# A change to a kernel

A Trainium2 kernel in raw Bass. Each change is traced through the code before it is run; then its result is given, and at the end why.

## The inputs

From the reference program:

~~~python
kernel_name = 'mk_flamingo_gated_d1_seqx_r4_f37d0c'
~~~

The reference program's inputs, by name, type and shape:

~~~text
x: float32 [32, 128, 256]
ctx_1024: float32 [32, 128, 256]
g_xattn: float32 [1]
g_ffn: float32 [1]
L0_xattn_w_q: float32 [256, 256]
L0_xattn_b_q: float32 [256]
L0_xattn_w_k: float32 [256, 256]
L0_xattn_b_k: float32 [256]
L0_xattn_w_v: float32 [256, 256]
L0_xattn_b_v: float32 [256]
L0_xattn_w_o: float32 [256, 256]
L0_xattn_b_o: float32 [256]
L0_ffn_W1: float32 [8, 256, 1024]
L0_ffn_b1: float32 [8, 1024]
L0_ffn_W2: float32 [8, 1024, 256]
L0_ffn_b2: float32 [8, 256]
L0_ffn_Wr: float32 [256, 8]
L0_ffn_br: float32 [8]
~~~

## The kernel

This version passes the check below. Parts that the changes do not touch are left out, as marked.

~~~python
import concourse.bass as bass
from concourse import mybir
from contextlib import ExitStack
F32 = mybir.dt.float32
F16 = mybir.dt.float16
BF16 = mybir.dt.bfloat16
I32 = mybir.dt.int32
ALU = mybir.AluOpType
ACT = mybir.ActivationFunctionType
AX = mybir.AxisListType.X
P = 128
B, S, D = 32, 128, 256
T = B * S
HEADS, DK = 16, 16
KC = D // P
H = 1024
HC = H // P
E = 8
GT = 2
NG = B // GT
PAIRS = HEADS // 2
VA = DK + 1
WIDE = 6
MANY = 8
PRODUCTS = ((0, 0), (0, 1), (1, 0), (0, 2), (2, 0), (1, 1))
STACK = len(PRODUCTS) * DK
QUADS = 4 * GT
EPS = 1e-5
MASKED = 1e30
SPAN = 4
STEP = 2.0 ** 31
FUTURE = 2.0 ** 28
TILE = 2 * P
REG = T + TILE
ROW = D + E + 8
MAIN_TILES = (2 * T + E * (TILE - 1)) // TILE
ALL_TILES = E * T // TILE
EARLY = 4
RING = 8
X_SCALE = 1024.0
LOADS = 2 * KC + 1
OFF_BIG = 1.0e6
def padding(eng, env, experts):
    eng.wait_ge(env["pad_rows_ready"], 1)
    for e in experts:
        place = eng.value_load(env["padplace"][0:1, e:e + 1], min_val=0, max_val=E * REG)
        eng.dma_start(env["xs_dram"][bass.ds(place, TILE), :].rearrange("(h p) r -> p h r", h=2),
                      env["padrow"][:, :].unsqueeze(1).to_broadcast([P, 2, ROW])).then_inc(env["pads_in"], 16)
def load_rows(sp, env, where, xh, j):
    row = sp.value_load(where, min_val=0, max_val=E * REG)
    rows = env["xs_dram"][bass.ds(row, TILE), :]
    for part in range(2):
        for k in range(KC):
            at = (part * D + k * P) // 2
            sp.dma_start(xh[:, part, k, :], rows[:, at:at + P // 2].bitcast(F16),
                         transpose=True).then_inc(env["row_in"][j], 16)
    sp.dma_start(env["gates"][j][:, :, :], rows[:, D:].rearrange("(h p) r -> p h r", h=2)
                 ).then_inc(env["row_in"][j], 16)
def load_weights(sp, wts, w_dram, e, done):
    for layer in range(2):
        sp.dma_start(wts[:, e, 4096 * layer:4096 * (layer + 1)], w_dram[e, layer]).then_inc(done, 16)
class Links:
    def __init__(self, eng, sem):
        self.eng, self.sem, self.k = eng, sem, 0
    def __call__(self, ins):
        self.k += 1
        ins.then_inc(self.sem, 1)
        self.eng.wait_ge(self.sem, self.k)
    def later(self, ins):
        self.k += 1
        ins.then_inc(self.sem, 1)
    def wait(self):
        self.eng.wait_ge(self.sem, self.k)
    def restart(self):
        if self.k:
            self.eng.sem_clear(self.sem)
        self.k = 0
def there(g):
    return 0 <= g < NG if isinstance(g, int) else True
def bass_flamingo(nc, x, ctx_in, g_xattn, g_ffn, w_q, b_q, w_k, b_k, w_v, b_v, w_o, b_o,
                  W1, b1, W2, b2, Wr, br, out):
    xs_dram = nc.dram_tensor("token_rows", [E * REG + TILE, ROW], F32, kind="Internal").ap()
    w_dram = nc.dram_tensor("split_weights", [E, 2, P, 2 * 2048], F16, kind="Internal").ap()
    with ExitStack() as stack:
        def sb(name, shape, dt=F32):
            return stack.enter_context(nc.sbuf_tensor(name, shape, dt))
        def sem(name):
            return stack.enter_context(nc.semaphore(name))
        wts = sb("wts", [P, E, 4 * 2048], F16)
# ... lines 90 to 116 left out
        padrow = sb("padrow", [P, ROW])
# ... lines 118 to 124 left out
        most = sb("most", [P, 1])
        mostint = sb("mostint", [1, 1], I32)
        tile_no = sb("tile_no", [1, MAIN_TILES])
        past = sb("past", [1, MAIN_TILES, E])
        te, ts = sb("te", [1, MAIN_TILES]), sb("ts", [1, MAIN_TILES])
        tile_no_int = te[:, :].bitcast(I32)
        tile_expert, tile_row = sb("tile_expert", [1, ALL_TILES], I32), sb("tile_row", [1, ALL_TILES], I32)
        numbers_made, pad_rows_ready, table_ready = sem("numbers_made"), sem("pad_rows_ready"), sem("table_ready")
        b1_sums, b1_total, most_ready, most_total = sem("b1_sums"), sem("b1_total"), sem("most_ready"), sem("most_total")
        scales_ready, weights_in, pads_in = sem("scales_ready"), sem("weights_in"), sem("pads_in")
        rows_placed, ties_in, row_in = sem("rows_placed"), sem("ties_in"), [sem(f"row_in{i}") for i in range(RING)]
        first_xh = [sb(f"xh{i}", [P, 2, KC, TILE], F16) for i in range(2)]
        gates = [sb(f"gates{i}", [P, 2, ROW - D]) for i in range(RING)]
        bank = [stack.enter_context(nc.psum_tensor(f"bank{i}", [P, 512], F32)) for i in range(8)]
        MOSTS, B1SUM = bank[3][0:1, 0:P], bank[4][:, 0:E]
        env = dict(locals())
        attention_and_routing(nc, env)
        experts(nc, env)
def attention_and_routing(nc, env):
# ... lines 144 to 146 left out
     b1t, stage, split, all_slots, wts, tile_no_int, numbers_made, weights_in) = (env[k] for k in (
         "x", "ctx_in", "g_xattn", "g_ffn", "w_q", "b_q", "w_k", "b_k", "w_v", "b_v", "w_o", "b_o",
         "W1", "b1", "W2", "Wr", "br", "out", "xs_dram", "w_dram", "bank", "qst", "kst", "qfull", "kfull", "ident",
         "negident", "qsteps", "ksteps", "earlier", "ones16", "rank1", "rank0", "ones8", "region0",
         "base", "mostsel", "tgx", "tgf", "gates_in", "power", "wscale", "wsquares", "padrow",
         "b1t", "stage", "split", "all_slots", "wts", "tile_no_int", "numbers_made", "weights_in"))
    with ExitStack() as stack:
        def sb(name, shape, dt=F32):
            return stack.enter_context(nc.sbuf_tensor(name, shape, dt))
        def sem(name):
            return stack.enter_context(nc.semaphore(name))
# ... lines 158 to 168 left out
        q_rest, k_rest = (sb(name, [P, 2, GT * P]) for name in ("q_rest", "k_rest"))
        va = [sb(f"va{i}", [P, GT, HEADS, VA]) for i in range(2)]
        rowmax = [sb(f"rowmax{i}", [P, 4], BF16) for i in range(2)]
        cover = [env["first_xh"][i // 2][:, i % 2, :, :].rearrange("p k t -> p (k t)").bitcast(BF16)
                 .rearrange("p (a k) -> p a k", a=4) for i in range(4)]
        probs = [sb(f"probs{i}", [P, 4, P]) for i in range(4)]
        rden = sb("rden", [P, HEADS])
# ... lines 176 to 196 left out
        BT = bank[0]
        PJA, PJB = bank[1], bank[2]
        SB = [bank[3], bank[4]]
        TB = [bank[5], bank[6]]
        OB = bank[7]
        ALLSUM = PJA[:, GT * MANY * E:GT * MANY * E + 4]
        consts = sem("consts")
        first_params, params = sem("first_params"), sem("params")
# ... lines 205 to 249 left out
        def free_bt(pe, g, k):
            w = bt_before(g, k)
            if w:
                pe.wait_ge(*w)
        def loop_over_groups(eng, it):
            turn = 2 * EARLY
            def written_out(lo, hi):
                for g in range(lo, hi):
                    it(g, g % 2, g // 2, g < turn, g - 1 < turn)
# ... lines 259 to 267 left out
        def half_of(e, layer, part, stays, c):
            if stays:
                at = 4096 * layer + 2048 * part
                return wts[:, bass.ds(e, 1), at + c.start:at + c.stop].rearrange("p a n -> p (a n)")
            return split[layer][:, part, c]
        def arrived(eng, sems, g, par, dmas=1, ok=True):
            if ok:
                eng.wait_ge(sems[par], (g - par) * (8 * dmas) + 16 * dmas)
        def settled(eng):
            eng.sem_inc(waits_taken, 1)
        def when(eng, ok, s, value):
            if ok:
                eng.wait_ge(s, value)
        with nc.Block() as block:
            @block.sync
            def _(sp):
                def load(dst, src, done=params):
                    sp.dma_start(dst, src).then_inc(done, 16)
                def group_rows(a, g):
                    return a[bass.ds(g * (GT * P), GT * P), :].rearrange("(b p) d -> p b d", p=P)
                def it(g, par, half, stays, stayed):
# ... lines 289 to 308 left out
                    if isinstance(g, int) and g == -2:
# ... lines 310 to 328 left out
                                             steps[STACK:P, :].unsqueeze(1).to_broadcast([P - STACK, HEADS * GT, P])
                                             ).then_inc(steps_placed, 16)
                        load(out[T:T + P, :], padrow[:, 0:D])
                        for half in range(2):
                            at = E * REG + half * P
                            load(xs_dram[at:at + P, :], padrow[:, :])
                    if there(g + 1):
                        for w, src, st, made, dst_ready in (
                                (1, keys, kst, (k_first, k_second, keys_ready), kst_ready),
# ... lines 338 to 362 left out
                    settled(sp)
                    arrived(sp, w_stored, NG - 2 + i - 2 * EARLY, i)
                    settled(sp)
                sp.wait_ge(params, 16 * 10)
                sp.wait_ge(env["table_ready"], 1)
                sp.wait_ge(env["pads_in"], 16 * E)
                sp.wait_ge(env["rows_placed"], 1)
                for j in range(2):
                    load_rows(sp, env, env["tile_row"][0:1, j:j + 1], env["first_xh"][j], j)
            @block.gpsimd
            def _(pool):
# ... lines 374 to 389 left out
                pool.iota(ints[:, 1, :], pattern=[[1, 8]], base=1, channel_multiplier=0).then_inc(consts, 1)
                pool.iota(ints[:, 2, :], pattern=[[REG, 8]], base=0, channel_multiplier=0).then_inc(consts, 1)
                for i in range(2):
                    pool.iota(pay[i][:, :, D + E:D + E + 1].bitcast(I32), pattern=[[P, GT], [0, 1]],
# ... lines 394 to 407 left out
                def it(g, par, half, stays, stayed):
                    for n in range(QUADS):
                        if n in (1, 5) and there(g - 1):
                            b = n // 4
                            pool.wait_ge(var2_ready, (g - 1) * GT + b + 1)
                            pool.tensor_tensor(rs2[:, b:b + 1], mv2[:, b, 1:2], power[:, 0:1],
                                               ALU.pow).then_inc(rstd2_ready, 1)
                        if n in (3, 7) and there(g - 1):
                            b = n // 4
                            pool.wait_ge(row_high, (g - 1) * GT + b + 1)
                            settled(pool)
                            pool.tensor_tensor(split_row[1 - par][b][:, D:2 * D], x2n[b], split_row[1 - par][b][:, 0:D],
                                               ALU.subtract).then_inc(row_low, 1)
                        if n == 2 and there(g):
                            arrived(pool, x_loaded, g, par)
                            when(pool, there(g - 2), x2_ready, (g - 1) * GT)
                            pool.wait_ge(bias_ready, 1)
                            pool.tensor_tensor(xb[par][:, :, :], xin[par][:, :, :],
                                               bo_all[:, :].unsqueeze(1).to_broadcast([P, GT, D]),
                                               ALU.add).then_inc(xb_ready, 1)
                        if there(g):
                            pool.wait_ge(max_ready, g * QUADS + n + 1)
                            settled(pool)
                            when(pool, n >= 4 or there(g - 1), st_psum, g * QUADS + n - 3)
                            settled(pool)
                            pool.affine_select(out=cover[n % 4][:, :, :],
                                               in_=rowmax[n % 2][:, :].unsqueeze(2).to_broadcast([P, 4, P]),
                                               compare_op=ALU.is_ge, fill=MASKED, base=0, pattern=[[0, 4], [-1, P]],
                                               channel_multiplier=1).then_inc(cover_ready, 1)
                        if n in (3, 4, 6, 7) and there(g - 2):
                            b, r = divmod((3, 4, 6, 7).index(n), 2)
                            if n == 3:
                                pool.wait_ge(slots_ready, g - 1)
                                settled(pool)
                            if r == 0:
                                pool.wait_ge(row_low, (g - 2) * GT + b + 1)
                                settled(pool)
                            pool.indirect_dma_start(
                                out=xs_dram[:, :],
                                out_offset=bass.IndirectOffsetOnAxis(ap=slots[par][:, b, r:r + 1], axis=0),
                                in_=pay[par][:, b, :], in_offset=None,
                                bounds_check=E * REG - 1, oob_is_err=False).then_inc(scattered[b][par], 16)
                        if n == 7 and there(g + 2):
                            pool.wait_ge(var1_ready, g + 3)
                            when(pool, there(g + 1), xn_ready, g + 2)
                            pool.tensor_tensor(rs1[:, :], mv1[:, :, 1], power[:, 0:GT],
                                               ALU.pow).then_inc(rstd1_ready, 1)
# ... lines 455 to 479 left out
            def _(act):
                def first_part(g, g1, par, n):
                    w, dst, ps, psum, done, restacked = (
                        (1, keys, k_psum, PJB, k_first, kst_ready) if n == 1 else
                        (0, queries, q_psum, PJA, q_first, qst_ready))
                    act.wait_ge(ps, g1 + 1)
                    arrived(act, restacked, g, par, 6, there(g))
                    for odd in range(2):
                        last = act.activation(dst[:, 0, odd, :], psum[:, 256 * odd:256 * odd + 256],
                                              ACT.Identity, bias=bqk[:, w, odd:odd + 1])
                    last.then_inc(done, 1)
                def it(g, par, half, stays, stayed):
                    g1, p1 = g + 1, 1 - par
                    for n in range(QUADS):
                        if isinstance(g, int) and g == -1 and n == 1:
                            act.wait_ge(first_params, 16 * 6)
                        if isinstance(g, int) and g == -1 and n == 2:
                            act.wait_ge(params, 16 * 10)
                            act.activation(tgx[:, :], gates_in[:, 0:1], ACT.Tanh).then_inc(tanh_ready, 1)
                            act.activation(tgf[:, :], gates_in[:, 1:2], ACT.Tanh).then_inc(tanh_ready, 1)
                        if n == 1 and there(g1):
                            first_part(g, g1, par, n)
                        q, pg = (QUADS + n - 2, g - 1) if n < 2 else (n - 2, g)
                        if there(pg):
# ... lines 504 to 506 left out
                            act.activation(probs[q % 4][:, :, :].rearrange("p a q -> p (a q)"), TB[q % 2][:, :],
                                           ACT.Exp, scale=float(DK) ** -0.5).then_inc(exp_ready, 1)
                        if n == 0 and there(g1):
                            act.wait_ge(cT_psum, g1 + 1)
                            when(act, there(g), v_psum, g + 1)
                            act.activation(cT[:, :, :].rearrange("p k t -> p (k t)"), BT[:, :],
                                           ACT.Copy).then_inc(cT_ready, 1)
                        if n == 0 and there(g - 2):
                            act.wait_ge(shifted_ready, g - 1)
# ... lines 516 to 577 left out
                def variance(src, bn_, mv, done):
                    step(dve.bn_stats(bn_, src))
                    step(dve.bn_aggr(mv, bn_))
                    dve.tensor_scalar(mv[:, 1:2], mv[:, 1:2], EPS, X_SCALE ** -2, ALU.add, ALU.mult).then_inc(done, 1)
# ... lines 582 to 594 left out
                def third(g1, p1, n):
                    dst, left, second, done, restacked = (
                        (keys, k_rest, k_second, keys_ready, kst_ready) if n == 2 else
                        (queries, q_rest, q_second, queries_ready, qst_ready))
                    dve.wait_ge(second, g1 + 1)
                    arrived(dve, restacked, g1 - 1, 1 - p1, 6, there(g1 - 1))
                    dve.tensor_tensor(dst[:, 2, :, :], left[:, :, :], dst[:, 1, :, :], ALU.subtract).then_inc(done, 1)
                def normalise(g, b):
                    t = g * GT + b
                    dve.wait_ge(pv_psum, (t + 1) * 4)
                    when(dve, there(g - 1), aoT_psum, t - 1)
                    o = OB[:, 0:HEADS * VA].rearrange("p (h v) -> p h v", h=HEADS)
                    step(dve.reciprocal(rden[:, :], o[:, :, DK]))
                    dve.tensor_tensor(ao[b][:, :, :], o[:, :, 0:DK],
                                      rden[:, :].unsqueeze(2).to_broadcast([P, HEADS, DK]),
                                      ALU.mult).then_inc(ao_ready, 1)
                def residual(g, b, psum, i):
                    t = g * GT + b
                    dve.wait_ge(o_psum, t + 1)
                    dve.wait_ge(xb_ready, g + 1)
                    arrived(dve, x2_stored, g - 2, i, 1, there(g - 2))
                    dve.scalar_tensor_tensor(out=x2[i][:, b, :], in0=psum[:, 0:D], scalar=tgx[:, 0:1],
                                             in1=xb[i][:, b, :], op0=ALU.mult, op1=ALU.add).then_inc(x2_ready, 1)
                    dve.wait_ge(x2_ready, t + 1)
                    variance(x2[i][:, b, :], bn[:, b, :], mv2[:, b, :], var2_ready)
                def norm2(g, b, i):
                    dve.wait_ge(rstd2_ready, g * GT + b + 1)
                    when(dve, there(g - 1), row_low, g * GT - 1 + b)
                    when(dve, there(g - 1), x2T_psum, g * GT - 1 + b)
                    dve.tensor_scalar(x2n[b], x2[i][:, b, :], mv2[:, b, 0:1], rs2[:, b:b + 1],
                                      ALU.subtract, ALU.mult).then_inc(xn2_ready, 1)
                def over_ranks(a):
                    return a.unsqueeze(2).to_broadcast([P, GT, 8, E])
# ... lines 628 to 766 left out
            def _(pe):
                pe.wait_ge(dve_consts, 1)
                def transposes(parts, done):
                    for i, (src, n) in enumerate(parts):
                        last = pe.transpose(BT[:, i * P:(i + 1) * P], src, ident[:, :])
                    last.then_inc(done, 1)
                def product(psum, lhsT, rhs):
                    for k in range(KC):
                        last = pe.matmul(psum, lhsT(k), rhs(k), start=k == 0, stop=k == KC - 1)
                    return last
                def it(g, par, half, stays, stayed):
                    g1, p1 = g + 1, 1 - par
                    for n in range(QUADS):
# ... lines 780 to 842 left out
                            transposes([(cin[p1][:, b, k * P:(k + 1) * P], 0) for k in range(KC) for b in range(GT)],
                                       cT_psum)
                        if isinstance(g, int) and g == 0 and n == 0:
                            pe.wait_ge(params, 16 * 10)
                        if n == 0 and there(g - 1):
                            pe.wait_ge(aoT_ready, (g - 1) * GT + 1)
                            pe.wait_ge(w_read, g)
# ... lines 850 to 909 left out
def rows_of_tiles(dve, step, env, lo, hi):
    n = hi - lo
    small, tile_no = env["small"], env["tile_no"][:, 0:n]
    past, te, ts = env["past"][:, 0:n, :], env["te"][:, 0:n], env["ts"][:, 0:n]
    tile_expert, tile_row = env["tile_expert"][:, lo:hi], env["tile_row"][:, lo:hi]
    def by_tile(a):
        return a.unsqueeze(1).to_broadcast([1, n, E])
    step(dve.tensor_tensor(past, tile_no.unsqueeze(2).to_broadcast([1, n, E]), by_tile(small[0:1, 5, :]), ALU.is_ge))
    step(dve.tensor_reduce(te, past, AX, ALU.add))
    step(dve.tensor_tensor(past, past, by_tile(small[0:1, 3, :]), ALU.mult))
    step.later(dve.tensor_scalar(tile_expert, te, float(E - 1), None, ALU.min))
    step(dve.tensor_reduce(ts, past, AX, ALU.add))
    step(dve.tensor_tensor(ts, tile_no, ts, ALU.subtract))
    step.later(dve.tensor_scalar(te, te, float(REG), None, ALU.mult))
    step(dve.tensor_scalar(ts, ts, float(TILE), None, ALU.mult))
    step(dve.tensor_tensor(ts, ts, te, ALU.add))
    step(dve.tensor_scalar(tile_row, ts, float(E * REG), None, ALU.min))
# ... lines 927 to 932 left out
         "tile_no_int", "tile_no", "numbers_made",
# ... lines 934 to 957 left out
    step(dve.scalar_tensor_tensor(out=small[:, 0, :], in0=wsquares[:, 0, :], scalar=256.0,
                                  in1=B1SUM, op0=ALU.mult, op1=ALU.add))
# ... lines 960 to 968 left out
def experts(nc, env):
    (out, b2, xs_dram, w_dram, bank, wts, ident, region0, base, mostsel, wscale, wsquares, padrow,
     b1t, all_slots, gscale, hscale, yscale, mostint, tile_no, tile_expert, tile_row, weights_in, first_xh, gates) = (
# ... lines 972 to 975 left out
    with ExitStack() as stack:
        def sb(name, shape, dt=F32):
            return stack.enter_context(nc.sbuf_tensor(name, shape, dt))
        def sem(name):
            return stack.enter_context(nc.semaphore(name))
        b2_all = sb("b2_all", [P, E, D])
        xh = first_xh + [sb(f"xh{i}", [P, 2, KC, TILE], F16) for i in range(2, RING)]
        hf = sb("hf", [P, HC, TILE])
        hh = [sb(f"hh{i}", [P, 2, HC, TILE], F16) for i in range(2)]
        yb = [sb(f"yb{i}", [P, 2, D]) for i in range(2)]
        yg = [sb(f"yg{i}", [P, 2, D]) for i in range(2)]
        HB = bank[1:5]
        YB = [bank[5], bank[6]]
        b2_in = sem("b2_in")
        row_in = env["row_in"]
        added = [sem(f"added{i}") for i in range(2)]
        h_psum, gelu_ready, split_ready = sem("h_psum"), sem("gelu_ready"), sem("split_ready")
        y_psum, yb_ready, yg_ready = sem("y_psum"), sem("yb_ready"), sem("yg_ready")
        rest_ready = sem("rest_ready")
        dve_steps, pool_steps, waits_taken = sem("dve_steps"), sem("pool_steps"), sem("waits_taken")
        def settled(eng):
            eng.sem_inc(waits_taken, 1)
        def pipeline(eng, it, lo, hi):
            def peeled(a, b):
                for i in range(a, b):
                    it(i, i % RING, lambda k, i=i: lo <= i + k < hi)
            first = -(-(lo + 1) // RING) * RING if hi > MAIN_TILES else hi
            rounds = (hi - 3 - first) // RING if hi > MAIN_TILES else 0
            peeled(lo - 2, first)
            if rounds:
                with eng.Fori(0, rounds) as u:
                    for m in range(RING):
                        it(u * RING + (first + m), m, lambda k: True)
            peeled(first + RING * rounds, hi)
        def all_tiles(eng, it):
            pipeline(eng, it, 0, MAIN_TILES)
            ties = eng.value_load(mostint[0:1, 0:1], min_val=0, max_val=E)
            with eng.If(ties > 2):
                eng.wait_ge(rest_ready, 1)
                pipeline(eng, it, MAIN_TILES, ALL_TILES)
        def when(eng, ok, s, value):
            if ok:
                eng.wait_ge(s, value)
        def before(i, n):
            return i >= n if isinstance(i, int) else True
        def expert_of(eng, i):
            return eng.value_load(tile_expert[0:1, bass.ds(i, 1)], min_val=0, max_val=E - 1)
        def added_value(i):
            return i * 16 + 16
        with nc.Block() as block:
            @block.sync
            def _(sp):
                def it(i, m, there):
                    if there(2) and not (isinstance(i, int) and i < 0):
                        j = i + 2
                        when(sp, before(j, RING), added[1], added_value(j - RING))
                        settled(sp)
                        load_rows(sp, env, tile_row[0:1, bass.ds(j, 1)], xh[(m + 2) % RING], (m + 2) % RING)
                    if isinstance(i, int) and i == -1:
                        sp.dma_start(b2_all[:, :, :].rearrange("p e d -> p (e d)"), b2.partition_broadcast(P)).then_inc(b2_in, 16)
                    if isinstance(i, int) and -1 <= i <= 1:
                        for e in {-1: (EARLY,), 0: (EARLY + 1,), 1: range(EARLY + 2, E)}[i]:
                            sp.wait_ge(weights_in, 16 * 2 * e)
                            load_weights(sp, wts, w_dram, e, weights_in)
                all_tiles(sp, it)
                sp.wait_ge(weights_in, 16 * 2 * E)
                sp.wait_ge(b2_in, 16)
            @block.gpsimd
            def _(pool):
                def it(i, m, there):
                    if there(0):
                        for half in range(2):
                            pool.wait_ge(yg_ready, i * 2 + half + 1)
                            when(pool, half == 1 or before(i, 1), added[1 - half],
                                 added_value(i if half == 1 else i - 1))
                            settled(pool)
                            numbers = gates[m][:, half, E:E + 1].bitcast(I32)
                            pool.indirect_dma_start(
                                out=out[:, :], out_offset=bass.IndirectOffsetOnAxis(ap=numbers, axis=0),
                                in_=yg[m % 2][:, half, :], in_offset=None, compute_op=ALU.add
                                ).then_inc(added[half], 16)
                def last(tiles):
                    for half in range(2):
                        pool.wait_ge(added[half], added_value(tiles - 1))
                pipeline(pool, it, 0, MAIN_TILES)
                last(MAIN_TILES)
                ties = pool.value_load(mostint[0:1, 0:1], min_val=0, max_val=E)
                with pool.If(ties > 2):
                    pipeline(pool, it, MAIN_TILES, ALL_TILES)
                    last(ALL_TILES)
            @block.scalar
            def _(act):
                def it(i, m, there):
                    if there(1):
                        e = expert_of(act, i + 1)
                        for quarter in range(4):
                            act.wait_ge(h_psum, (i + 1) * 4 + quarter + 1)
                            when(act, before(i + 1, 1), split_ready, i * 4 + quarter + 1)
                            for c in (2 * quarter, 2 * quarter + 1):
                                last = act.activation(
                                    hf[:, c, :], HB[quarter][:, c % 2 * TILE:(c % 2 + 1) * TILE],
                                    ACT.Gelu, bias=b1t[:, bass.ds(e, 1), c], scale=gscale[:, bass.ds(e, 1)])
                            last.then_inc(gelu_ready, 1)
                    if there(0):
                        e = expert_of(act, i)
                        act.wait_ge(yb_ready, i + 1)
                        when(act, before(i, 2), added[1], added_value(i - 2))
                        for half in range(2):
                            act.activation(yg[m % 2][:, half, :], yb[m % 2][:, half, :], ACT.Copy,
                                           scale=gates[m][:, half, bass.ds(e, 1)]).then_inc(yg_ready, 1)
                all_tiles(act, it)
            @block.vector
            def _(dve):
                step = Links(dve, dve_steps)
                def it(i, m, there):
                    if there(1):
                        e = expert_of(dve, i + 1)
                        b = (m + 1) % 2
                        for quarter in range(4):
                            c = slice(2 * quarter, 2 * quarter + 2)
                            dve.wait_ge(gelu_ready, (i + 1) * 4 + quarter + 1)
                            when(dve, quarter == 0 and before(i + 1, 2), y_psum, i)
                            high = hh[b][:, 0, c, :].rearrange("p c t -> p (c t)")
                            full = hf[:, c, :].rearrange("p c t -> p (c t)")
                            step(dve.tensor_scalar(high, full, hscale[:, bass.ds(e, 1)], None, ALU.mult))
                            dve.scalar_tensor_tensor(out=hh[b][:, 1, c, :].rearrange("p c t -> p (c t)"), in0=full,
                                                     scalar=hscale[:, bass.ds(e, 1)], in1=high,
                                                     op0=ALU.mult, op1=ALU.subtract).then_inc(split_ready, 1)
                    if there(0):
                        e = expert_of(dve, i)
                        if isinstance(i, int) and i == 0:
                            dve.wait_ge(b2_in, 16)
                        dve.wait_ge(y_psum, i + 1)
                        when(dve, before(i, 2), yg_ready, (i - 1) * 2)
                        dve.scalar_tensor_tensor(out=yb[m % 2][:, :, :],
                                                 in0=YB[m % 2][:, :].rearrange("p (h d) -> p h d", h=2),
                                                 scalar=yscale[:, bass.ds(e, 1)],
                                                 in1=b2_all[:, bass.ds(e, 1), :].to_broadcast([P, 2, D]),
                                                 op0=ALU.mult, op1=ALU.add).then_inc(yb_ready, 1)
                    settled(dve)
                    step.restart()
                settled(dve)
                step.restart()
                pipeline(dve, it, 0, MAIN_TILES)
                ties = dve.value_load(mostint[0:1, 0:1], min_val=0, max_val=E)
                with dve.If(ties > 2):
                    for lo in range(MAIN_TILES, ALL_TILES, MAIN_TILES):
                        step(dve.tensor_scalar(tile_no[:, :], tile_no[:, :], float(MAIN_TILES), None, ALU.add))
                        rows_of_tiles(dve, step, env, lo, min(lo + MAIN_TILES, ALL_TILES))
                    dve.sem_inc(rest_ready, 1)
                    step.restart()
                    pipeline(dve, it, MAIN_TILES, ALL_TILES)
            @block.tensor
            def _(pe):
                expert = {}
                def it(i, m, there):
                    if there(0):
                        expert[0] = expert[1] if m > 0 and not isinstance(i, int) else expert_of(pe, i)
                    if there(1):
                        expert[1] = expert_of(pe, i + 1)
                    if there(1):
                        b = (m + 1) % 2
                        terms = [(wp, xp, k) for wp, xp in ((0, 0), (0, 1), (1, 0)) for k in range(KC)]
                        pe.wait_ge(row_in[(m + 1) % RING], row_value(i + 1, (m + 1) % RING))
                        pe.wait_ge(weights_in, expert[1] * (16 * 2) + 16 * 2)
                        settled(pe)
                        for c in range(HC):
                            when(pe, c % 2 == 0 and before(i + 1, 1), gelu_ready, i * 4 + c // 2 + 1)
                            for q, (wp, xp, k) in enumerate(terms):
                                at = wp * 2048 + k * H + c * P
                                last = pe.matmul(HB[c // 2][:, c % 2 * TILE:(c % 2 + 1) * TILE],
                                                 wts[:, bass.ds(expert[1], 1), at:at + P], xh[(m + 1) % RING][:, xp, k, :],
                                                 start=q == 0, stop=q == 5)
                            if c % 2 == 1:
                                last.then_inc(h_psum, 1)
                    if there(0):
                        b = m % 2
                        when(pe, before(i, 2), yb_ready, i - 1)
                        terms = [(hp, wp, c) for quarter in range(4) for hp, wp in ((0, 0), (1, 0), (0, 1))
                                 for c in (2 * quarter, 2 * quarter + 1)]
                        for half in range(2):
                            for q, (hp, wp, c) in enumerate(terms):
                                if half == 0 and q % 6 == 0:
                                    pe.wait_ge(split_ready, i * 4 + q // 6 + 1)
                                at = 4096 + wp * 2048 + c * D
                                last = pe.matmul(YB[b][:, half * D:(half + 1) * D],
                                                 hh[b][:, hp, c, half * P:(half + 1) * P],
                                                 wts[:, bass.ds(expert[0], 1), at:at + D], start=q == 0, stop=q == 23)
                        last.then_inc(y_psum, 1)
                def row_value(i, m):
                    return (i - m) * (16 * LOADS // RING) + 16 * LOADS
                all_tiles(pe, it)
def kernel(**inputs):
# ... lines 1169 to 1173 left out
    def w(name):
        return a["L0_xattn_w_" + name].T
    def bias(name):
        return a["L0_xattn_b_" + name]
# ... lines 1178 to 1190 left out
    aps = [nc.dram_tensor(f"in_{k}", v.shape, mybir.dt.from_np(v.dtype), kind="ExternalInput").ap()
           for k, v in arrays.items()]
    out = nc.dram_tensor("out_rows", [T + P, D], F32, kind="ExternalOutput").ap()
# ... lines 1194 to 1197 left out
~~~

## The check

Each version is built for the chip and then run in the instruction-level simulator with its race detector on. The run must end, and the outputs must be finite and agree with the reference within bounds. A version can fail by a data race, a semaphore race, a deadlock, NaN or inf, wrong values, a read of memory that it has not written, or a refusal by the build. The simulator fills memory that was never written with NaN and refuses most reads of bytes that still belong to an earlier tile.

## Change 1, to the kernel above

~~~diff
--- before.py
+++ after.py
@@ -30,13 +30,14 @@
 SPAN = 4
 STEP = 2.0 ** 31
 FUTURE = 2.0 ** 28
-TILE = 2 * P
+TILE = P
 REG = T + TILE
 ROW = D + E + 8
 MAIN_TILES = (2 * T + E * (TILE - 1)) // TILE
 ALL_TILES = E * T // TILE
 EARLY = 4
 RING = 8
+AHEAD = 4
 X_SCALE = 1024.0
 LOADS = 2 * KC + 1
 OFF_BIG = 1.0e6
@@ -44,8 +45,7 @@
     eng.wait_ge(env["pad_rows_ready"], 1)
     for e in experts:
         place = eng.value_load(env["padplace"][0:1, e:e + 1], min_val=0, max_val=E * REG)
-        eng.dma_start(env["xs_dram"][bass.ds(place, TILE), :].rearrange("(h p) r -> p h r", h=2),
-                      env["padrow"][:, :].unsqueeze(1).to_broadcast([P, 2, ROW])).then_inc(env["pads_in"], 16)
+        eng.dma_start(env["xs_dram"][bass.ds(place, TILE), :], env["padrow"][:, :]).then_inc(env["pads_in"], 16)
 def load_rows(sp, env, where, xh, j):
     row = sp.value_load(where, min_val=0, max_val=E * REG)
     rows = env["xs_dram"][bass.ds(row, TILE), :]
@@ -54,8 +54,7 @@
             at = (part * D + k * P) // 2
             sp.dma_start(xh[:, part, k, :], rows[:, at:at + P // 2].bitcast(F16),
                          transpose=True).then_inc(env["row_in"][j], 16)
-    sp.dma_start(env["gates"][j][:, :, :], rows[:, D:].rearrange("(h p) r -> p h r", h=2)
-                 ).then_inc(env["row_in"][j], 16)
+    sp.dma_start(env["gates"][j][:, :], rows[:, D:]).then_inc(env["row_in"][j], 16)
 def load_weights(sp, wts, w_dram, e, done):
     for layer in range(2):
         sp.dma_start(wts[:, e, 4096 * layer:4096 * (layer + 1)], w_dram[e, layer]).then_inc(done, 16)
@@ -125,16 +124,17 @@
         most = sb("most", [P, 1])
         mostint = sb("mostint", [1, 1], I32)
         tile_no = sb("tile_no", [1, MAIN_TILES])
-        past = sb("past", [1, MAIN_TILES, E])
-        te, ts = sb("te", [1, MAIN_TILES]), sb("ts", [1, MAIN_TILES])
-        tile_no_int = te[:, :].bitcast(I32)
         tile_expert, tile_row = sb("tile_expert", [1, ALL_TILES], I32), sb("tile_row", [1, ALL_TILES], I32)
+        tile_no_int = tile_row[:, 0:MAIN_TILES]
+        scratch = wts[0:1, E - 1, 0:2 * MAIN_TILES * (E + 2)].bitcast(F32)
+        past = scratch[:, 0:MAIN_TILES * E].rearrange("p (n e) -> p n e", e=E)
+        te, ts = (scratch[:, MAIN_TILES * (E + i):MAIN_TILES * (E + i + 1)] for i in range(2))
         numbers_made, pad_rows_ready, table_ready = sem("numbers_made"), sem("pad_rows_ready"), sem("table_ready")
         b1_sums, b1_total, most_ready, most_total = sem("b1_sums"), sem("b1_total"), sem("most_ready"), sem("most_total")
         scales_ready, weights_in, pads_in = sem("scales_ready"), sem("weights_in"), sem("pads_in")
         rows_placed, ties_in, row_in = sem("rows_placed"), sem("ties_in"), [sem(f"row_in{i}") for i in range(RING)]
-        first_xh = [sb(f"xh{i}", [P, 2, KC, TILE], F16) for i in range(2)]
-        gates = [sb(f"gates{i}", [P, 2, ROW - D]) for i in range(RING)]
+        first_xh = [sb(f"xh{i}", [P, 2, KC, TILE], F16) for i in range(4)]
+        gates = [sb(f"gates{i}", [P, ROW - D]) for i in range(RING)]
         bank = [stack.enter_context(nc.psum_tensor(f"bank{i}", [P, 512], F32)) for i in range(8)]
         MOSTS, B1SUM = bank[3][0:1, 0:P], bank[4][:, 0:E]
         env = dict(locals())
@@ -169,7 +169,7 @@
         q_rest, k_rest = (sb(name, [P, 2, GT * P]) for name in ("q_rest", "k_rest"))
         va = [sb(f"va{i}", [P, GT, HEADS, VA]) for i in range(2)]
         rowmax = [sb(f"rowmax{i}", [P, 4], BF16) for i in range(2)]
-        cover = [env["first_xh"][i // 2][:, i % 2, :, :].rearrange("p k t -> p (k t)").bitcast(BF16)
+        cover = [env["first_xh"][i][:, :, :, :].rearrange("p c k t -> p (c k t)").bitcast(BF16)
                  .rearrange("p (a k) -> p a k", a=4) for i in range(4)]
         probs = [sb(f"probs{i}", [P, 4, P]) for i in range(4)]
         rden = sb("rden", [P, HEADS])
@@ -329,9 +329,7 @@
                                              steps[STACK:P, :].unsqueeze(1).to_broadcast([P - STACK, HEADS * GT, P])
                                              ).then_inc(steps_placed, 16)
                         load(out[T:T + P, :], padrow[:, 0:D])
-                        for half in range(2):
-                            at = E * REG + half * P
-                            load(xs_dram[at:at + P, :], padrow[:, :])
+                        load(xs_dram[E * REG:E * REG + TILE, :], padrow[:, :])
                     if there(g + 1):
                         for w, src, st, made, dst_ready in (
                                 (1, keys, kst, (k_first, k_second, keys_ready), kst_ready),
@@ -363,7 +361,7 @@
                     settled(sp)
                     arrived(sp, w_stored, NG - 2 + i - 2 * EARLY, i)
                     settled(sp)
-                sp.wait_ge(params, 16 * 10)
+                sp.wait_ge(params, 16 * 9)
                 sp.wait_ge(env["table_ready"], 1)
                 sp.wait_ge(env["pads_in"], 16 * E)
                 sp.wait_ge(env["rows_placed"], 1)
@@ -979,16 +977,17 @@
         def sem(name):
             return stack.enter_context(nc.semaphore(name))
         b2_all = sb("b2_all", [P, E, D])
-        xh = first_xh + [sb(f"xh{i}", [P, 2, KC, TILE], F16) for i in range(2, RING)]
-        hf = sb("hf", [P, HC, TILE])
+        table = dict(env, past=sb("past", [1, MAIN_TILES, E]), te=sb("te", [1, MAIN_TILES]), ts=sb("ts", [1, MAIN_TILES]))
+        xh = first_xh + [sb(f"xh{i}", [P, 2, KC, TILE], F16) for i in range(4, RING)]
+        hf = [sb(f"hf{i}", [P, HC, TILE]) for i in range(2)]
         hh = [sb(f"hh{i}", [P, 2, HC, TILE], F16) for i in range(2)]
-        yb = [sb(f"yb{i}", [P, 2, D]) for i in range(2)]
-        yg = [sb(f"yg{i}", [P, 2, D]) for i in range(2)]
+        yb = [sb(f"yb{i}", [P, D]) for i in range(2)]
+        yg = [sb(f"yg{i}", [P, D]) for i in range(2)]
         HB = bank[1:5]
         YB = [bank[5], bank[6]]
         b2_in = sem("b2_in")
         row_in = env["row_in"]
-        added = [sem(f"added{i}") for i in range(2)]
+        added = sem("added")
         h_psum, gelu_ready, split_ready = sem("h_psum"), sem("gelu_ready"), sem("split_ready")
         y_psum, yb_ready, yg_ready = sem("y_psum"), sem("yb_ready"), sem("yg_ready")
         rest_ready = sem("rest_ready")
@@ -1000,8 +999,8 @@
                 for i in range(a, b):
                     it(i, i % RING, lambda k, i=i: lo <= i + k < hi)
             first = -(-(lo + 1) // RING) * RING if hi > MAIN_TILES else hi
-            rounds = (hi - 3 - first) // RING if hi > MAIN_TILES else 0
-            peeled(lo - 2, first)
+            rounds = (hi - AHEAD - first) // RING if hi > MAIN_TILES else 0
+            peeled(lo - AHEAD, first)
             if rounds:
                 with eng.Fori(0, rounds) as u:
                     for m in range(RING):
@@ -1026,17 +1025,16 @@
             @block.sync
             def _(sp):
                 def it(i, m, there):
-                    if there(2) and not (isinstance(i, int) and i < 0):
-                        j = i + 2
-                        when(sp, before(j, RING), added[1], added_value(j - RING))
+                    if there(AHEAD) and not (isinstance(i, int) and i + AHEAD < 2):
+                        j, k = i + AHEAD, (m + AHEAD) % RING
+                        when(sp, before(j, RING), added, added_value(j - RING))
                         settled(sp)
-                        load_rows(sp, env, tile_row[0:1, bass.ds(j, 1)], xh[(m + 2) % RING], (m + 2) % RING)
-                    if isinstance(i, int) and i == -1:
+                        load_rows(sp, env, tile_row[0:1, bass.ds(j, 1)], xh[k], k)
+                    if isinstance(i, int) and i == 2 - AHEAD:
                         sp.dma_start(b2_all[:, :, :].rearrange("p e d -> p (e d)"), b2.partition_broadcast(P)).then_inc(b2_in, 16)
-                    if isinstance(i, int) and -1 <= i <= 1:
-                        for e in {-1: (EARLY,), 0: (EARLY + 1,), 1: range(EARLY + 2, E)}[i]:
-                            sp.wait_ge(weights_in, 16 * 2 * e)
-                            load_weights(sp, wts, w_dram, e, weights_in)
+                    if isinstance(i, int) and 0 <= i < E - EARLY:
+                        sp.wait_ge(weights_in, 16 * 2 * (EARLY + i))
+                        load_weights(sp, wts, w_dram, EARLY + i, weights_in)
                 all_tiles(sp, it)
                 sp.wait_ge(weights_in, 16 * 2 * E)
                 sp.wait_ge(b2_in, 16)
@@ -1044,19 +1042,15 @@
             def _(pool):
                 def it(i, m, there):
                     if there(0):
-                        for half in range(2):
-                            pool.wait_ge(yg_ready, i * 2 + half + 1)
-                            when(pool, half == 1 or before(i, 1), added[1 - half],
-                                 added_value(i if half == 1 else i - 1))
-                            settled(pool)
-                            numbers = gates[m][:, half, E:E + 1].bitcast(I32)
-                            pool.indirect_dma_start(
-                                out=out[:, :], out_offset=bass.IndirectOffsetOnAxis(ap=numbers, axis=0),
-                                in_=yg[m % 2][:, half, :], in_offset=None, compute_op=ALU.add
-                                ).then_inc(added[half], 16)
+                        pool.wait_ge(yg_ready, i + 1)
+                        when(pool, before(i, 1), added, added_value(i - 1))
+                        settled(pool)
+                        numbers = gates[m][:, E:E + 1].bitcast(I32)
+                        pool.indirect_dma_start(
+                            out=out[:, :], out_offset=bass.IndirectOffsetOnAxis(ap=numbers, axis=0),
+                            in_=yg[m % 2][:, :], in_offset=None, compute_op=ALU.add).then_inc(added, 16)
                 def last(tiles):
-                    for half in range(2):
-                        pool.wait_ge(added[half], added_value(tiles - 1))
+                    pool.wait_ge(added, added_value(tiles - 1))
                 pipeline(pool, it, 0, MAIN_TILES)
                 last(MAIN_TILES)
                 ties = pool.value_load(mostint[0:1, 0:1], min_val=0, max_val=E)
@@ -1068,21 +1062,21 @@
                 def it(i, m, there):
                     if there(1):
                         e = expert_of(act, i + 1)
-                        for quarter in range(4):
-                            act.wait_ge(h_psum, (i + 1) * 4 + quarter + 1)
-                            when(act, before(i + 1, 1), split_ready, i * 4 + quarter + 1)
-                            for c in (2 * quarter, 2 * quarter + 1):
+                        b = (m + 1) % 2
+                        for half in range(2):
+                            act.wait_ge(h_psum, (i + 1) * 2 + half + 1)
+                            when(act, before(i + 1, 2), split_ready, (i - 1) * 2 + half + 1)
+                            for c in range(4 * half, 4 * half + 4):
                                 last = act.activation(
-                                    hf[:, c, :], HB[quarter][:, c % 2 * TILE:(c % 2 + 1) * TILE],
+                                    hf[b][:, c, :], HB[2 * b + half][:, c % 4 * TILE:(c % 4 + 1) * TILE],
                                     ACT.Gelu, bias=b1t[:, bass.ds(e, 1), c], scale=gscale[:, bass.ds(e, 1)])
                             last.then_inc(gelu_ready, 1)
                     if there(0):
                         e = expert_of(act, i)
                         act.wait_ge(yb_ready, i + 1)
-                        when(act, before(i, 2), added[1], added_value(i - 2))
-                        for half in range(2):
-                            act.activation(yg[m % 2][:, half, :], yb[m % 2][:, half, :], ACT.Copy,
-                                           scale=gates[m][:, half, bass.ds(e, 1)]).then_inc(yg_ready, 1)
+                        when(act, before(i, 2), added, added_value(i - 2))
+                        act.activation(yg[m % 2][:, :], yb[m % 2][:, :], ACT.Copy,
+                                       scale=gates[m][:, bass.ds(e, 1)]).then_inc(yg_ready, 1)
                 all_tiles(act, it)
             @block.vector
             def _(dve):
@@ -1091,12 +1085,12 @@
                     if there(1):
                         e = expert_of(dve, i + 1)
                         b = (m + 1) % 2
-                        for quarter in range(4):
-                            c = slice(2 * quarter, 2 * quarter + 2)
-                            dve.wait_ge(gelu_ready, (i + 1) * 4 + quarter + 1)
-                            when(dve, quarter == 0 and before(i + 1, 2), y_psum, i)
+                        for half in range(2):
+                            c = slice(4 * half, 4 * half + 4)
+                            dve.wait_ge(gelu_ready, (i + 1) * 2 + half + 1)
+                            when(dve, half == 0 and before(i + 1, 2), y_psum, i)
                             high = hh[b][:, 0, c, :].rearrange("p c t -> p (c t)")
-                            full = hf[:, c, :].rearrange("p c t -> p (c t)")
+                            full = hf[b][:, c, :].rearrange("p c t -> p (c t)")
                             step(dve.tensor_scalar(high, full, hscale[:, bass.ds(e, 1)], None, ALU.mult))
                             dve.scalar_tensor_tensor(out=hh[b][:, 1, c, :].rearrange("p c t -> p (c t)"), in0=full,
                                                      scalar=hscale[:, bass.ds(e, 1)], in1=high,
@@ -1106,11 +1100,10 @@
                         if isinstance(i, int) and i == 0:
                             dve.wait_ge(b2_in, 16)
                         dve.wait_ge(y_psum, i + 1)
-                        when(dve, before(i, 2), yg_ready, (i - 1) * 2)
-                        dve.scalar_tensor_tensor(out=yb[m % 2][:, :, :],
-                                                 in0=YB[m % 2][:, :].rearrange("p (h d) -> p h d", h=2),
+                        when(dve, before(i, 2), yg_ready, i - 1)
+                        dve.scalar_tensor_tensor(out=yb[m % 2][:, :], in0=YB[m % 2][:, 0:D],
                                                  scalar=yscale[:, bass.ds(e, 1)],
-                                                 in1=b2_all[:, bass.ds(e, 1), :].to_broadcast([P, 2, D]),
+                                                 in1=b2_all[:, bass.ds(e, 1), :].rearrange("p a d -> p (a d)"),
                                                  op0=ALU.mult, op1=ALU.add).then_inc(yb_ready, 1)
                     settled(dve)
                     step.restart()
@@ -1121,7 +1114,7 @@
                 with dve.If(ties > 2):
                     for lo in range(MAIN_TILES, ALL_TILES, MAIN_TILES):
                         step(dve.tensor_scalar(tile_no[:, :], tile_no[:, :], float(MAIN_TILES), None, ALU.add))
-                        rows_of_tiles(dve, step, env, lo, min(lo + MAIN_TILES, ALL_TILES))
+                        rows_of_tiles(dve, step, table, lo, min(lo + MAIN_TILES, ALL_TILES))
                     dve.sem_inc(rest_ready, 1)
                     step.restart()
                     pipeline(dve, it, MAIN_TILES, ALL_TILES)
@@ -1140,27 +1133,26 @@
                         pe.wait_ge(weights_in, expert[1] * (16 * 2) + 16 * 2)
                         settled(pe)
                         for c in range(HC):
-                            when(pe, c % 2 == 0 and before(i + 1, 1), gelu_ready, i * 4 + c // 2 + 1)
+                            half = c // 4
+                            when(pe, c % 4 == 0 and before(i + 1, 2), gelu_ready, (i - 1) * 2 + half + 1)
                             for q, (wp, xp, k) in enumerate(terms):
                                 at = wp * 2048 + k * H + c * P
-                                last = pe.matmul(HB[c // 2][:, c % 2 * TILE:(c % 2 + 1) * TILE],
+                                last = pe.matmul(HB[2 * b + half][:, c % 4 * TILE:(c % 4 + 1) * TILE],
                                                  wts[:, bass.ds(expert[1], 1), at:at + P], xh[(m + 1) % RING][:, xp, k, :],
                                                  start=q == 0, stop=q == 5)
-                            if c % 2 == 1:
+                            if c % 4 == 3:
                                 last.then_inc(h_psum, 1)
                     if there(0):
                         b = m % 2
                         when(pe, before(i, 2), yb_ready, i - 1)
-                        terms = [(hp, wp, c) for quarter in range(4) for hp, wp in ((0, 0), (1, 0), (0, 1))
-                                 for c in (2 * quarter, 2 * quarter + 1)]
-                        for half in range(2):
-                            for q, (hp, wp, c) in enumerate(terms):
-                                if half == 0 and q % 6 == 0:
-                                    pe.wait_ge(split_ready, i * 4 + q // 6 + 1)
-                                at = 4096 + wp * 2048 + c * D
-                                last = pe.matmul(YB[b][:, half * D:(half + 1) * D],
-                                                 hh[b][:, hp, c, half * P:(half + 1) * P],
-                                                 wts[:, bass.ds(expert[0], 1), at:at + D], start=q == 0, stop=q == 23)
+                        terms = [(hp, wp, c) for half in range(2) for hp, wp in ((0, 0), (1, 0), (0, 1))
+                                 for c in range(4 * half, 4 * half + 4)]
+                        for q, (hp, wp, c) in enumerate(terms):
+                            if q % 12 == 0:
+                                pe.wait_ge(split_ready, i * 2 + q // 12 + 1)
+                            at = 4096 + wp * 2048 + c * D
+                            last = pe.matmul(YB[b][:, 0:D], hh[b][:, hp, c, :],
+                                             wts[:, bass.ds(expert[0], 1), at:at + D], start=q == 0, stop=q == 23)
                         last.then_inc(y_psum, 1)
                 def row_value(i, m):
                     return (i - m) * (16 * LOADS // RING) + 16 * LOADS
~~~

### Trace

1. The diff in order.
- Constants: `TILE` goes 256 → 128, so `REG` is 4224, `MAIN_TILES` is (8192 + 1016)//128 = 71 and `ALL_TILES` is 256. `AHEAD = 4` is new.
- `padding` and `load_rows`: one 128-row pad DMA per expert; `gates[j]` becomes 2-D; still five DMAs on `row_in[j]`.
- `bass_flamingo`: `past`, `te`, `ts` move into `wts[0:1, E - 1, ...]`; `tile_no_int` moves into `tile_row`; `first_xh` becomes four half-size buffers.
- `cover`: one `first_xh` buffer each.
- Sync prologue: two `xs_dram` pad loads become one.
- Sync epilogue: `params` wait 16·10 → 16·9.
- `experts` buffers: `table`, `xh`, two `hf`, 2-D `yb`/`yg`, one `added`.
- `pipeline`: `AHEAD` in the bounds.
- Sync, gpsimd, scalar, vector and tensor bodies: halves in place of quarters, new semaphore counts, new `HB` and `YB` indices.

2. Padding and row loads. `xs_dram[bass.ds(place, 128), :]` against `padrow[:, :]` is [128, ROW] on both sides. `pads_in` still gets one 16 per expert, and `pads_in, 16 * E` = 128 matches. In `load_rows`, each transpose reads [128 rows, 64 fp32], viewed as 128 fp16, into `xh[:, part, k, :]` of [128, 128]. Four transposes and one gates DMA make 80 per tile, and `LOADS` = 5 agrees. All transposes are on the one SP queue.

3. Scratch in `wts`. Size: 2·71·10 = 1420 fp16, that is 710 fp32, inside the 8192-element expert row. `past` takes 0:568, `te` 568:639, `ts` 639:710. Can a weight load for expert 7 overwrite it? The expert phase issues that load at i = 3, from the SP queue, which has already passed `sp.wait_ge(env["table_ready"], 1)`. The later table goes through `table`, with its own `past`, `te`, `ts`, so it does not touch loaded weights. The exact point of the `table_ready` increment is in left-out lines of `tile_table`. `tile_no_int` in `tile_row[:, 0:71]` is int32 of the right length; its reader is also left out.

4. `cover`. Each `first_xh[i]` is 2·2·128 = 512 fp16 per partition, and `cover` needs 4·128 = 512 bf16. The sizes match and the four buffers stay distinct.

5. Sync prologue. Before: `load(out[T:T + P, :], ...)` plus `for half in range(2): ... load(xs_dram[at:at + P, :], padrow[:, :])`, three DMAs with the default `done=params`. After: two. The range E·REG to E·REG + 128 covers the whole tail of the tensor, which has `E * REG + TILE` rows. Bytes are right; the number of `params` increments falls by 16.

6. Who waits on `params`? Sync's end wait goes from `16 * 10` to `16 * 9`. Two other waits are printed and appear in no hunk. Scalar: at g = -1, n = 2, `act.wait_ge(params, 16 * 10)` before the two `Tanh`. Tensor: at g = 0, n = 0, `pe.wait_ge(params, 16 * 10)`. Can `params` still reach 160?

7. Count `params`. Some loads on it sit in left-out lines of the sync prologue, so the total is taken from the waits. In the passing version all three waiters ask for 160, so at least ten DMAs increment it. If there were eleven, a wait for 160 could be met by different subsets of sixteenths, since each DMA adds its 16 from up to 16 engines finishing independently. The Trainium skill's page on DMA warns of just this mixing, and the race detector would have objected. So the old total is 160. The diff removes one load on `params` and adds none. The new total is 144, which is also the number the author wrote for Sync.

8. Consequence by hand. Activation in loop step g = -1 passes `first_params`, reaches n = 2 and waits for 160. The semaphore stops at 144. Activation's in-order stream never reaches the `tgx` Tanh, the later `cT` copies, nor any `exp_ready`. Tensor's code at g = 0 holds a wait for 160 too. Vector's `residual` needs `tgx` and `o_psum`, and Sync's later loop steps need stores fed by that work. No other printed line increments `params`. All depend on a count that no instruction can supply; this holds on every schedule.

9. Expert pipeline, remaining places. `peeled(-4, 71)` for the main tiles: Sync at i = -4 and -3 has j = 0, 1, skipped because the prologue loaded them; i = -2 loads j = 2 and also `b2_all`. At i = 4, j = 8, it waits `added` ≥ 16, the end of tile 0, before reusing slot 0. The rest pass: first = 72, rounds = (256 - 4 - 72)//8 = 22, last loop i = 247, j = 251 < 256; then `peeled(248, 256)`. Indices hold.

10. `hf` and `HB`. Tile t uses `b = t % 2`, banks 1 + 2b + half, columns c%4·128 up to 512, one full 2 KiB bank. For tile 2 (i = 1), PE waits `gelu_ready` ≥ 1 for half 0, which is tile 0 half 0. Activation waits `split_ready` ≥ 1, tile 0 half 0, before rewriting `hf[0]`. Vector waits `y_psum` ≥ 1 before rewriting `hh[0]`. Each count names the tile two back.

11. Output side. `YB[b][:, 0:D]` for tile 2 waits `yb_ready` ≥ 1; `yb` waits `yg_ready` ≥ 1; `yg` waits `added` ≥ 16. Gpsimd at tile i waits `added` ≥ 16i, so accumulating DMAs never overlap, as the Trainium skill asks for accumulating DMAs on the same bytes. In the main tiles weights for experts 4 to 7 load at i = 0 to 3, each behind a wait for 32·(4 + i).

12. Weighing. The expert-phase rewrite is consistent, and the scratch move is ordered as far as the printed lines show. The certain fault is met first, in the first group's prologue: two unchanged waits for 160 on a `params` that now ends at 144. The forecast is that Activation, then Tensor, stop for ever, so the run does not end.

Verdict before the run: it deadlocks (chance of passing: 4 in 100).

### Result

The version deadlocked.

~~~text
DeadlockException: Deadlock detected!
simulate(): machine quiescent with 19 timeline(s) still parked — deadlock:
  core 0 I-2005: parked on SemWait { wait: SyncWait { sync_type: semaphore, id: 122, ant_name: Some("params"), wait_mode: sem_ge_imm, wait_value: Some(160), wait_reg: None }, receive_overhead_ns: 8 }
  core 0 I-3106: parked on SemWait { wait: SyncWait { sync_type: semaphore, id: 154, ant_name: Some("k_second"), wait_mode: sem_ge_imm, wait_value: Some(1), wait_reg: None }, receive_overhead_ns: 7 }
[cut]
~~~

## Trying a fix

Steps 5 to 8 found this fault: `I-2005` is parked on `params` with `wait_value: Some(160)`, which the 144 of step 7 cannot meet. `k_second` at 1 is likely fallout; the message is cut. Both unchanged `16 * 10` waits must become `16 * 9`, keeping the single pad load.

~~~diff
--- before.py
+++ after.py
@@ -493,5 +493,5 @@
                             act.wait_ge(first_params, 16 * 6)
                         if isinstance(g, int) and g == -1 and n == 2:
-                            act.wait_ge(params, 16 * 10)
+                            act.wait_ge(params, 16 * 9)
                             act.activation(tgx[:, :], gates_in[:, 0:1], ACT.Tanh).then_inc(tanh_ready, 1)
                             act.activation(tgf[:, :], gates_in[:, 1:2], ACT.Tanh).then_inc(tanh_ready, 1)
@@ -842,5 +842,5 @@
                                        cT_psum)
                         if isinstance(g, int) and g == 0 and n == 0:
-                            pe.wait_ge(params, 16 * 10)
+                            pe.wait_ge(params, 16 * 9)
                         if n == 0 and there(g - 1):
                             pe.wait_ge(aoT_ready, (g - 1) * GT + 1)
~~~

With nine DMAs left on `params`, 144 is the full total, so all three printed waits again mean that every load has landed. The patch takes no space and adds no increment. A further wait for 160 in a left-out line would still stop the run, and the deadlock may have hidden a fault in the untested table scratch or expert loop. The printed counts there hold by hand, so a pass is likely. Chance of passing: 80 in 100.

The patched version passed the check.

The pass confirms that `params` reaches 144 and that both lowered waits are met; it was not run on a chip. The patch cures the fault: each wait falls by exactly the 16 of the load that the change removed, so nothing is loosened or given up, and the single pad DMA stays. The fallout reading of `k_second` guessed at left-out lines; the pass agrees with it. The two hunks were not tested apart.

## Why change 1 failed

The deciding rule is that a wait above the sum of all increments is met on no schedule; it follows from the code and the message. Before the change ten loads on `params` matched the full count that all three printed waits asked for. A chip would likely hang too (not run): the Trainium skill's page on debugging hangs names unsatisfiable semaphore waits as a cause.

The trace in hindsight. The forecast was right, and for the right cause; steps 5 to 8 decided it.

The arithmetic of steps 3, 7 and 9 holds on a recount: 710 fp32 of scratch, 160 - 16 = 144, 22 rounds from tile 72, last loop i = 247.

Step 7 inferred the old total from the waits, as some loads are left out. Its argument against an eleventh load is too strict: an increment ordered after the wait, or after the increments that the wait counted, does not race, so the detector need not have objected. The runs give what the verdict needs: the deadlock shows that `params` stays below 160 at the Activation wait, and the pass at `16 * 9` shows that it reaches 144. Step 3 also rested on left-out lines, for the `table_ready` increment and the reader of `tile_no_int`. The pass settles the scratch move, `hf` and `AHEAD` for the checker as far as its inputs ran them. Whether the `ties > 2` part ran is not shown, and nothing further is shown for a chip.

To carry over. When a change merges or drops instructions, DMAs or others, that increment a shared semaphore, recount its total and check every wait on it on every engine, including waits that no hunk touches.
